# A change to a kernel

A Trainium2 kernel in raw Bass for eight cores. Each change is traced through the code before it is run; then its result is given, and at the end why.

## The inputs

The reference program's inputs, by name, type and shape, before any split over the cores:

~~~text
L0_attn_hidden_states: float32 [2, 512, 512]
L0_attn_w_qa: float32 [512, 192]
L0_attn_g_qa: float32 [192]
L0_attn_w_qb: float32 [192, 6144]
L0_attn_w_kva: float32 [512, 128]
L0_attn_g_kva: float32 [64]
L0_attn_w_kvb: float32 [64, 8192]
L0_attn_w_o: float32 [4096, 512]
L0_ffn_lora_A: float32 [8, 16, 512]
L0_ffn_lora_B: float32 [8, 512, 16]
L0_ffn_W: float32 [512, 512]
L0_ffn_bias: float32 [512]
L0_ffn_lora_weights: float32 [8]
L0_c: float32 [2, 512]
L0_wmod: float32 [512, 3072]
~~~

## The kernel

This version passes the check below. Parts that the changes do not touch are left out, as marked.

~~~python
from contextlib import ExitStack
import numpy as np
import concourse.bass as bass
from concourse import mybir
CORES = 8
B, S, H = 2, 512, 512
NH = 32
QR, KVR, RD, ND, VD = 192, 64, 64, 128, 128
P = 128
KT = S // P
HC = H // P
QRB = QR - P
LAT = QR + KVR + RD
WQ_COLS = QR + KVR
GH = 4
G = NH // GH
SECTIONS = 6
SCALING = (ND + RD) ** -0.5
EPS_LN, EPS_RMS = 1e-5, 1e-6
SHIFT_A, SCALE_A, GATE_A, SHIFT_B, SCALE_B, GATE_B = range(SECTIONS)
WARM_UP = 16
KEEP_WARM = 3
KEEP_WARM_EARLY = 4
KEEP_WARM_LATE = 5
PIECES = (slice(0, H // 2), slice(H // 2, 3 * H // 4), slice(3 * H // 4, H))
T_LAG = 3
WO_LAG = 7
O_LAG = 10
PROBS = 6
RAW_WQ = 3
WO_RING = 6
W_RING = 4
EARLY_ABSORB = 4
ABSORBED_IN = {3: 4, 5: 5, 11: 6, 15: 7}
GATE_A_AT, GATE_B_AT = 6, 19
GATE_STEPS = (7, 10, 14), (20, 22, 27)
SUM_AT = {GATE_A: 0, SHIFT_B: 1, GATE_B: 2, SCALE_B: 0}
SUMMED_IN = {GATE_A: (-2, -1, 0, 0), SHIFT_B: (10, 11, 11, 12), GATE_B: (15, 15, 18, 18), SCALE_B: (23, 26, 30, 31)}
def build(nc, x, c_col, w_lat, g_lat_q, g_lat_k, wq_pack, rope_pack, wv_pack, wo_pack, w_mod,
          lora_a, lora_b, lora_w, w_ffn, bias, ident_in, rope_q, rope_k, out):
    fp32 = mybir.dt.float32
    f32r = mybir.dt.float32r
    ALU = mybir.AluOpType
    ACT = mybir.ActivationFunctionType
    AX_X = mybir.AxisListType.X
    ctx = ExitStack()
    with ctx:
        def sb(name, shape, dt=fp32, where=ctx):
            return where.enter_context(nc.sbuf_tensor(name, shape, dt))
        def sem(name):
            return ctx.enter_context(nc.semaphore(name))
        ident = sb("ident", [P, P])
        x_own = sb("x_own", [P, H])
        ropeq = sb("ropeq", [P, 2, RD])
        ropek = sb("ropek", [P, 2, KT, RD])
        gq = sb("gq", [P, 2])
        gk = sb("gk", [P, KVR])
        bias_b = sb("bias_b", [P, H])
        c_in = sb("c_in", [P, HC])
        e_col = sb("e_col", [P, HC])
        s_col = sb("s_col", [P, HC])
        ones = sb("ones", [P, P])
        mod_col = sb("mod_col", [P, 4, HC])
        stats = sb("stats", [P, KT, 6])
        mv = sb("mv", [P, KT, 2])
        sd = sb("sd", [P, KT])
        rs = sb("rs", [P, KT])
        shift = sb("shift", [P, KT])
        table = sb("table", [P, 1])
        eps_ln = sb("eps_ln", [P, 1])
        wm = sb("wm", [P, HC, H])
        mod_sum = sb("mod_sum", [P, 3, H])
        gates = sb("gates", [P, 2, H])
        kt_hi = sb("kt_hi", [P, S], f32r)
        kt_lo = sb("kt_lo", [P, S], f32r)
        kc = sb("kc", [P, KT, P], f32r)
        qa_hi = sb("qa_hi", [P, P], f32r)
        qa_lo = sb("qa_lo", [P, P], f32r)
        qb_hi = sb("qb_hi", [P, P], f32r)
        qb_lo = sb("qb_lo", [P, P], f32r)
        wq_in = sb("wq_in", [P, RAW_WQ, GH, WQ_COLS])
        rope_in = sb("rope_in", [P, RAW_WQ, 2, GH, RD])
        wh = sb("wh", [P, W_RING, 2, GH, P], f32r)
        wl = sb("wl", [P, W_RING, GH, P], f32r)
        first = ExitStack()
        x_rest = sb("x_rest", [P, KT - 1, H], where=first)
        xn = sb("xn", [P, KT, H], where=first)
        h_t = sb("h_t", [P, HC, S], where=first)
        w_l = sb("w_l", [P, HC, LAT], where=first)
        kp = sb("kp", [P, KT, P], where=first)
        k_raw = sb("k_raw", [P, KT, RD], where=first)
        k_rot = sb("k_rot", [P, KT, RD], where=first)
        sq_k = sb("sq_k", [P, KT, KVR], where=first)
        first.close()
        pt_hi = sb("pt_hi", [P, 2, KT, GH, P], f32r)
        pt_lo = sb("pt_lo", [P, 2, KT, GH, P], f32r)
        q_tok = sb("q_tok", [P, 2 * P])
        ssq = sb("ssq", [P, 1 + KT])
        nrm = sb("nrm", [P, 1 + KT])
        rms = sb("rms", [P, 1 + KT])
        qs = sb("qs", [P, GH, P])
        q_cos = sb("q_cos", [P, GH, RD])
        q_sin = sb("q_sin", [P, GH, RD])
        q_hi = sb("q_hi", [P, 2, GH * P], f32r)
        q_lo = sb("q_lo", [P, 2, GH * P], f32r)
        neg_max = sb("neg_max", [P, PROBS])
        row_sum = sb("row_sum", [P, PROBS])
        row_rec = sb("row_rec", [P, PROBS])
        x_sb = sb("x_sb", [P, GH * P])
        wv_in = sb("wv_in", [P, 2, GH, VD])
        v_hi = sb("v_hi", [P, 2, GH * P], f32r)
        v_lo = sb("v_lo", [P, 2, GH * P], f32r)
        wo_in = sb("wo_in", [P, 2, GH, H])
        early_mod = ExitStack()
        wm_a = sb("wm_a", [P, 2, HC, H], where=early_mod)
        early_mod.close()
        wo_hi = sb("wo_hi", [P, WO_RING, H], f32r)
        wo_lo = sb("wo_lo", [P, WO_RING, H], f32r)
        lora_a_sb = sb("lora_a_sb", [P, HC, P])
        lora_b_sb = sb("lora_b_sb", [P, H])
        lora_w_sb = sb("lora_w_sb", [P, 1])
        w_ffn_sb = sb("w_ffn_sb", [P, HC, H])
        lora_h = sb("lora_h", [P, P])
        late = ExitStack()
        x2 = sb("x2", [P, H], where=late)
        xn2 = sb("xn2", [P, H], where=late)
        h2 = sb("h2", [P, HC, P], where=late)
        y = sb("y", [P, H], where=late)
        late.close()
        probs = sb("probs", [P, PROBS, S])
        ps = [ctx.enter_context(nc.psum_tensor(f"ps{i}", [P, S], fp32)) for i in range(8)]
        s_bank, t_bank, pv_bank, q_bank, v_bank, o_bank = ps[0:2], ps[2:4], ps[4], ps[5], ps[6], ps[7]
        turn_bank, q_lat_bank, mod_bank = ps[0:4], ps[4], ps[5]
        kv_bank, kt_bank = (ps[6], ps[2]), ps[0:2]
        ld_c, ld_ident, ld_lat_q, ld_lat_k, ld_rope, ld_gain, ld_bias, ld_lora, ld_ffn, stored = (
            sem(n) for n in ("ld_c", "ld_ident", "ld_lat_q", "ld_lat_k", "ld_rope", "ld_gain", "ld_bias", "ld_lora", "ld_ffn",
                             "stored"))
        ld_x = [sem(f"ld_x{t}") for t in range(KT)]
        ld_mod = [[sem(f"ld_mod{s}_{k}") for k in range(HC)] for s in range(SECTIONS)]
        ld_wq, ld_rw, ld_wvo = ([sem(f"{n}{g}") for g in range(G)] for n in ("ld_wq", "ld_rw", "ld_wvo"))
        dve_step, pool_step = sem("dve_step"), sem("pool_step")
        ones_ready, e_ready, silu_ready, shift_ready, var_ready, sd_ready, xn_act, xn_dve, turned, mod_done, mod_ready = (
            sem(n) for n in ("ones_ready", "e_ready", "silu_ready", "shift_ready", "var_ready", "sd_ready", "xn_act", "xn_dve",
                             "turned", "mod_done", "mod_ready"))
        own_modulated, rest_act, rest_dve = (sem(n) for n in ("own_modulated", "rest_act", "rest_dve"))
        q_lat_done, kv_done, q_squared, k_squared, q_nrm, k_nrm, q_tok_ready, kp_ready, kc_ready = (
            sem(n) for n in ("q_lat_done", "kv_done", "q_squared", "k_squared", "q_nrm", "k_nrm",
                             "q_tok_ready", "kp_ready", "kc_ready"))
        scale_act, scale_added = sem("scale_act"), sem("scale_added")
        scale_summed, k_rope_copied, k_roped = (sem(n) for n in ("scale_summed", "k_rope_copied", "k_roped"))
        q_lat_turned, k_turned, qlat_hi, qlat_lo, kt_hi_ready, kt_lo_ready = (
            sem(n) for n in ("q_lat_turned", "k_turned", "qlat_hi", "qlat_lo", "kt_hi_ready", "kt_lo_ready"))
        absorbed, w_hi_ready, w_lo_ready, rope_hi_ready, rope_lo_ready = (
            sem(n) for n in ("absorbed", "w_hi_ready", "w_lo_ready", "rope_hi_ready", "rope_lo_ready"))
        q_done, q_copied, q_roped, qt_done, q_hi_ready, q_lo_ready = (
            sem(n) for n in ("q_done", "q_copied", "q_roped", "qt_done", "q_hi_ready", "q_lo_ready"))
        s_done, max_ready, exp_done, rec_ready, normed, normed_dve, t_done, t_hi_ready, t_lo_ready = (
            sem(n) for n in ("s_done", "max_ready", "exp_done", "rec_ready", "normed", "normed_dve", "t_done", "t_hi_ready",
                             "t_lo_ready"))
        pv_done, x_ready, v_done, v_hi_ready, v_lo_ready, wo_hi_ready, wo_lo_ready, o_done = (
            sem(n) for n in ("pv_done", "x_ready", "v_done", "v_hi_ready", "v_lo_ready", "wo_hi_ready", "wo_lo_ready",
                             "o_done"))
        chunk_summed = sem("chunk_summed")
        mod2_ready = sem("mod2_ready")
        o_half, w_ffn_gated = sem("o_half"), sem("w_ffn_gated")
        wo_lo_dve, gate_size = sem("wo_lo_dve"), sem("gate_size")
# ... lines 167 to 174 left out
        def slots():
            return range(NH)
        def tokens(t):
            return x_own[:, :] if t == 0 else x_rest[:, t - 1, :]
        def group_in(g):
            return g if 0 <= g < G else None
        def absorb_bank(g):
            return (o_bank, t_bank[1], o_bank, v_bank)[g] if g < EARLY_ABSORB else v_bank
        def key_half(k):
            tiles = slice(2 * k, 2 * k + 2)
            return tiles, slice(2 * k * P, 2 * (k + 1) * P), kv_bank[k][:, 0:2 * P].rearrange("p (t d) -> p t d", d=P)
        def copied_before(i):
            return 2 if GATE_B_AT < i else 0
        def on_vector(i):
            return i >= WO_LAG and i % GH == GH - 1
        def split_on_vector(m):
            return m in (NH - 5, NH - 3, NH - 1)
        def wo_split_by(m):
            before = sum(split_on_vector(n) for n in range(m + 1))
            return (wo_lo_dve, before) if split_on_vector(m) else (wo_lo_ready, m + 1 - before)
        def ffn_bank(k):
            return (t_bank[1], pv_bank, v_bank)[k][:, 0:PIECES[k].stop - PIECES[k].start]
        def queries_by(g):
            return g + 2 if g >= 0 else 0
        def query_part(g, half):
            heads = slice(2 * half, 2 * half + 2) if g == 0 else slice(0, GH)
            return (half + 1 if g == 0 else queries_by(g), heads, slice(heads.start * P, heads.stop * P),
                    q_lat_bank if g == 0 and half else q_bank)
        def values_of(g):
            return v_hi[:, g % 2, :], v_lo[:, g % 2, :]
        def normed_by(i):
            before = sum(on_vector(n) for n in range(i + 1))
            return (normed_dve, before) if on_vector(i) else (normed, i + 1 - before)
        def wait_count(eng, semaphore, count):
            if count > 0:
                eng.wait_ge(semaphore, count)
        @block.sync
        def _(sp):
            def load_wq(g):
                if g >= RAW_WQ:
                    sp.wait_ge(absorbed, g - RAW_WQ + 1)
                    sp.wait_ge(rope_lo_ready, 2 * (g - RAW_WQ + 1))
                sp.dma_start(wq_in[:, g % RAW_WQ], wq_pack[g]).then_inc(ld_wq[g], 16)
                sp.dma_start(rope_in[:, g % RAW_WQ], rope_pack[g]).then_inc(ld_rw[g], 16)
            def load_wo(g):
                if g >= 2:
                    sp.wait_ge(v_done, g - 1)
                    sp.wait_ge(wo_lo_ready, GH * (g - 1))
                sp.dma_start(wv_in[:, g % 2], wv_pack[g]).then_inc(ld_wvo[g], 16)
                sp.dma_start(wo_in[:, g % 2], wo_pack[g]).then_inc(ld_wvo[g], 16)
            def load_mod(section, sections_before):
                wait_count(sp, mod_summed, sections_before)
                for k in range(HC):
                    sp.dma_start(wm[:, k, :], w_mod[section, :, k, :]).then_inc(ld_mod[section][k], 16)
# ... lines 229 to 241 left out
            sp.dma_start(ropek[:, :, :, :], rope_k).then_inc(ld_rope, 16)
            sp.dma_start(ropeq[:, :, :], rope_q).then_inc(ld_rope, 16)
            load_mod(GATE_A, 0)
            for g in range(1, RAW_WQ):
                load_wq(g)
            load_wq(3)
            load_wo(0)
            load_wq(4)
            load_wo(1)
            for g in range(5, G):
                load_wq(g)
            for g in range(2, G):
                if g <= 4:
                    load_mod((SHIFT_B, GATE_B, SCALE_B)[g - 2], g + 1)
                load_wo(g)
                if g == 5:
                    sp.dma_start(bias_b[:, :], bias.partition_broadcast(P)).then_inc(ld_bias, 16)
                    sp.dma_start(lora_a_sb[:, :, :], lora_a).then_inc(ld_lora, 16)
                    sp.dma_start(lora_b_sb[:, :], lora_b).then_inc(ld_lora, 16)
                    sp.dma_start(lora_w_sb[:, :], lora_w).then_inc(ld_lora, 16)
                    sp.dma_start(w_ffn_sb[:, :, :], w_ffn).then_inc(ld_ffn, 16)
            for k, cols in enumerate(PIECES):
                sp.wait_ge(y_ready, k + 1)
                sp.dma_start(out[:, cols], y[:, cols]).then_inc(stored, 16)
            sp.wait_ge(stored, 16 * len(PIECES))
        @block.tensor
        def _(pe):
            mm = nc.tensor.matmul
            turn = nc.tensor.transpose
            def mod_columns(bank, col, place):
                for n in range(HC):
                    last = mm(bank[:, col + n:col + n + 1], mod_sum[:, place, n * P:(n + 1) * P], ones[:, 0:1],
                              start=True, stop=True)
                return last
            def mod_rows(bank, place):
                return mm(bank[:, :], ones[:, :], mod_sum[:, place, :], start=True, stop=True)
            def absorb(g):
                pe.wait_ge(ld_wq[g], 16)
                bank = absorb_bank(g)
                for h in range(GH):
                    mm(bank[:, h * P:h * P + KVR], wq_in[:, g % RAW_WQ, h, 0:P], wq_in[:, g % RAW_WQ, h, QR:WQ_COLS],
                       start=True, stop=True)
                for h in range(GH):
                    last = mm(bank[0:QRB, h * P + KVR:(h + 1) * P], wq_in[:, g % RAW_WQ, h, P:QR],
                              wq_in[:, g % RAW_WQ, h, QR:WQ_COLS], start=True, stop=True)
                last.then_inc(absorbed, 1)
            def query(g, half=0):
                _, heads, cols, bank = query_part(g, half)
                pe.wait_ge(w_hi_ready, 2 * (g + 1))
                pe.wait_ge(w_lo_ready, 2 * (g + 1))
                pe.wait_ge(rope_hi_ready, g + 1)
                pe.wait_ge(rope_lo_ready, 2 * (g + 1))
                if g == 0:
                    pe.wait_ge(qlat_hi, 2)
                    pe.wait_ge(qlat_lo, 2)
                else:
                    pe.wait_ge(q_lo_ready, queries_by(g - 1))
                hi_a = wh[:, g % W_RING, 0, heads].rearrange("p h d -> p (h d)")
                lo_a = wl[:, g % W_RING, heads].rearrange("p h d -> p (h d)")
                hi_lo_b = wh[:, g % W_RING, 1, heads].rearrange("p h d -> p (h d)")
                mm(bank[:, cols], qa_lo[:, :], hi_a, start=True, stop=False)
                mm(bank[:, cols], qa_hi[:, :], lo_a, start=False, stop=False)
                mm(bank[:, cols], qb_lo[:, :], hi_lo_b, start=False, stop=False)
                mm(bank[:, cols], qb_hi[:, :], hi_lo_b, start=False, stop=False)
                mm(bank[:, cols], qa_hi[:, :], hi_a, start=False, stop=True).then_inc(q_done, 1)
            def turn_query(g, half=0):
                count, heads, _, bank = query_part(g, half)
                pe.wait_ge(q_roped, count)
                for h in range(heads.start, heads.stop):
                    last = turn(bank[:, h * P:(h + 1) * P], qs[:, h, :], ident[:, :])
                last.then_inc(qt_done, 1)
            def keep_warm(count, bank=o_bank):
                for _ in range(count):
                    mm(bank[:, 0:P], ones[:, :], ones[:, :], start=True, stop=True)
            def key_latents(t):
                for c in range(HC):
                    last = mm(kv_bank[t // 2][:, t % 2 * P:(t % 2 + 1) * P], h_t[:, c, t * P:(t + 1) * P], w_l[:, c, QR:LAT],
                              start=(c == 0), stop=(c == HC - 1))
                if t % 2:
                    last.then_inc(kv_done, 1)
            def turn_keys(k):
                pe.wait_ge(kp_ready, k + 1)
                pe.wait_ge(k_roped, k + 1)
                for t in range(2):
                    last = turn(kt_bank[k][:, t * P:(t + 1) * P], kp[:, 2 * k + t, :], ident[:, :])
                last.then_inc(k_turned, 1)
            pe.wait_ge(ones_ready, 1)
            keep_warm(WARM_UP)
            pe.wait_ge(ld_ident, 16)
            def turn_tokens(t):
                pe.wait_ge(xn_act if t < 2 else xn_dve, t + 1 if t < 2 else t - 1)
                for c in range(HC):
                    last = turn(turn_bank[c][:, t * P:(t + 1) * P], xn[:, t, c * P:(c + 1) * P], ident[:, :])
                last.then_inc(turned, 1)
            turn_tokens(0)
            keep_warm(KEEP_WARM_EARLY)
            pe.wait_ge(scale_act, HC)
            pe.wait_ge(scale_added, 1)
            for n in range(HC // 2):
                cols = slice(n * P, (n + 1) * P)
                for k, part in enumerate((mod_sum[:, 0, cols], wm_a[:, 0, 2, cols], wm_a[:, 0, 3, cols])):
                    mm(mod_bank[:, n:n + 1], part, ones[:, 0:1], start=(k == 0), stop=(k == HC - 2))
            pe.wait_ge(scale_summed, 2)
            for n in range(HC // 2, HC):
                mm(mod_bank[:, n:n + 1], mod_sum[:, 0, n * P:(n + 1) * P], ones[:, 0:1], start=True, stop=True)
            keep_warm(KEEP_WARM)
            pe.wait_ge(mod_summed, 2)
            mod_columns(mod_bank, HC, 1).then_inc(mod_done, 1)
            keep_warm(KEEP_WARM)
            pe.wait_ge(ld_lat_q, 16)
            for c in range(HC):
                pe.wait_ge(own_modulated, c + 1)
                last = mm(q_lat_bank[:, 0:QR], h_t[:, c, 0:P], w_l[:, c, 0:QR], start=(c == 0), stop=(c == HC - 1))
            last.then_inc(q_lat_done, 1)
            pe.wait_ge(ld_lat_k, 16)
            key_latents(0)
            for t in range(1, KT):
                turn_tokens(t)
            absorb(0)
            pe.wait_ge(q_tok_ready, 1)
            for j in range(2):
                last = turn(q_bank[:, j * P:(j + 1) * P], q_tok[:, j * P:(j + 1) * P], ident[:, :])
            last.then_inc(q_lat_turned, 1)
            pe.wait_ge(rest_act, 2)
            pe.wait_ge(rest_dve, 2)
            for t in range(1, KT):
                key_latents(t)
            query(0, 0)
            query(0, 1)
            turn_keys(0)
            absorb(1)
            turn_query(0, 0)
            turn_keys(1)
            turn_query(0, 1)
            def scores(i):
                g, h = divmod(i, GH)
                new_queries = h == 0 or (g == 0 and h == 2)
                count = query_part(g, h // 2)[0]
                if new_queries:
                    pe.wait_ge(q_hi_ready, count)
                if i == 0:
                    pe.wait_ge(kt_lo_ready, 1)
# ... lines 384 to 387 left out
                if new_queries:
                    pe.wait_ge(q_lo_ready, count)
                mm(bank[:, :], q_lo[:, g % 2, cols], kt_hi[:, :], start=False, stop=False)
                if i == 0:
                    pe.wait_ge(kt_lo_ready, 2)
                mm(bank[:, :], q_hi[:, g % 2, cols], kt_lo[:, :], start=False, stop=True).then_inc(s_done, 1)
            def turn_probs(i):
                pe.wait_ge(*normed_by(i))
                if i == 1:
                    pe.wait_ge(w_lo_ready, 2 * 2)
                wait_count(pe, t_lo_ready, i - 1)
                for j in range(KT):
                    last = turn(t_bank[i % 2][:, j * P:(j + 1) * P], probs[:, i % PROBS, j * P:(j + 1) * P], ident[:, :])
                last.then_inc(t_done, 1)
            def weigh_latents(g, part):
                if part is pt_hi:
                    pe.wait_ge(t_hi_ready, GH * (g + 1))
                    if g == 0:
                        pe.wait_ge(kc_ready, 2)
                    wait_count(pe, x_ready, g)
                else:
                    pe.wait_ge(t_lo_ready, GH * (g + 1))
                for j in range(KT):
                    last = mm(pv_bank[:, :], kc[:, j, :], part[:, g % 2, j].rearrange("p h q -> p (h q)"),
                              start=(part is pt_hi and j == 0), stop=(part is pt_lo and j == KT - 1))
                last.then_inc(pv_half if part is pt_hi else pv_done, 1)
            def values(g):
                pe.wait_ge(ld_wvo[g], 32)
                pe.wait_ge(x_ready, g + 1)
                wait_count(pe, v_lo_ready, g)
                wait_count(pe, w_lo_ready, 2 * min(G, EARLY_ABSORB + g + 2))
                wait_count(pe, extra_copied, copied_before(GH * (g + 2) + 1))
                for h in range(GH):
                    cols = slice(h * P, (h + 1) * P)
                    last = mm(v_bank[:, cols], wv_in[:, g % 2, h, :], x_sb[:, cols], start=True, stop=True)
                last.then_inc(v_done, 1)
# ... lines 424 to 436 left out
            def project_last_group():
# ... lines 438 to 440 left out
                for k in range(2):
                    pe.wait_ge(exp_done, NH)
                    half = slice(k * H // 2, (k + 1) * H // 2)
                    for h in range(GH):
                        m = NH - GH + h
                        pe.wait_ge(*wo_split_by(m))
                        cols, r = slice(h * P, (h + 1) * P), m % WO_RING
                        bank = s_bank[k][:, 0:H // 2]
                        mm(bank, lo[:, cols], wo_hi[:, r, half], start=(h == 0), stop=False)
                        mm(bank, hi[:, cols], wo_lo[:, r, half], start=False, stop=False)
                        last = mm(bank, hi[:, cols], wo_hi[:, r, half], start=False, stop=(h == GH - 1))
                    last.then_inc(o_half, 1)
            for i in slots():
# ... lines 454 to 527 left out
        def _(dve):
            v = nc.vector
            chain = [0]
            def link(ins):
                chain[0] += 1
                ins.then_inc(dve_step, 1)
                dve.wait_ge(dve_step, chain[0])
            dve.wait_ge(ones_ready, 2)
            dve.wait_ge(e_ready, 1)
            link(v.tensor_scalar(e_col[:, :], e_col[:, :], 1.0, None, ALU.add))
            link(v.reciprocal(e_col[:, :], e_col[:, :]))
            v.tensor_tensor(s_col[:, :], c_in[:, :], e_col[:, :], ALU.mult).then_inc(silu_ready, 1)
            def sum_chunk(place, rows, k, cols=slice(0, H)):
                total = mod_sum[:, place, cols]
                if k == 0:
                    return v.tensor_scalar(total, rows, s_col[:, 0:1], None, ALU.mult)
                return v.scalar_tensor_tensor(total, rows, s_col[:, k:k + 1], total, ALU.mult, ALU.add)
            def norm_tokens(n):
                tiles = (range(1), range(1, KT))[n]
                for t in tiles:
                    dve.wait_ge(ld_x[t], 16)
                    last = v.bn_stats(stats[:, t, :], tokens(t))
                link(last)
                for t in tiles:
                    last = v.bn_aggr(mv[:, t, :], stats[:, t, :])
                last.then_inc(var_ready, 1)
            def norm_scales(n):
                part = (slice(0, 1), slice(1, KT))[n]
                dve.wait_ge(var_ready, n + 1)
                dve.wait_ge(sd_ready, n + 1)
                link(v.reciprocal(rs[:, part], sd[:, part]))
                v.scalar_tensor_tensor(shift[:, part], mv[:, part, 0], -1.0, rs[:, part], ALU.mult,
                                       ALU.mult).then_inc(shift_ready, 1)
            norm_tokens(0)
            norm_scales(0)
            dve.wait_ge(silu_ready, 1)
            for section, place, first_col, done in ((SCALE_A, 0, H // 2, scale_summed), (SHIFT_A, 1, 0, mod_summed)):
                width = (H - first_col) // 2
                for k in range(HC):
                    dve.wait_ge(ld_mod[section][k], 16)
                    for n in range(2):
                        cols = slice(first_col + n * width, first_col + (n + 1) * width)
                        if k > 0:
                            dve.wait_ge(dve_step, chain[0] - 1)
                        last = sum_chunk(place, wm_a[:, place, k, cols], k, cols)
                        if k < HC - 1:
                            last.then_inc(dve_step, 1)
                            chain[0] += 1
                        else:
                            last.then_inc(done, 1)
                            dve.wait_ge(dve_step, chain[0])
            norm_tokens(1)
            norm_scales(1)
            dve.wait_ge(shift_ready, 2)
            for t in range(2, KT):
                v.tensor_scalar(xn[:, t, :], tokens(t), mv[:, t, 0:1], rs[:, t:t + 1],
                                ALU.subtract, ALU.mult).then_inc(xn_dve, 1)
            def absorbed_low(g):
                dve.wait_ge(w_hi_ready, 2 * (g + 1))
                bank = absorb_bank(g)
                parts = bank[:, :].rearrange("p (h a d) -> p a h d", a=2, d=KVR)
                v.tensor_tensor(wl[:, g % W_RING, :, 0:KVR], parts[:, 0], wh[:, g % W_RING, 0, :, 0:KVR].bitcast(fp32),
                                ALU.subtract).then_inc(w_lo_ready, 1)
                v.tensor_tensor(wh[QRB:P, g % W_RING, 1, :, 0:KVR], parts[0:QRB, 1],
                                wh[0:QRB, g % W_RING, 1, :, 0:KVR].bitcast(fp32), ALU.subtract).then_inc(w_lo_ready, 1)
            def rope_query(g, which=0):
                count, heads, _, _ = query_part(g, which)
                dve.wait_ge(q_copied, count)
                def by_head(table):
                    return table.unsqueeze(1).broadcast_to((P, heads.stop - heads.start, table.shape[1]))
                half = RD // 2
                v.tensor_tensor(q_cos[:, heads, :], qs[:, heads, KVR:P], by_head(ropeq[:, 0, :]), ALU.mult)
                v.tensor_tensor(q_sin[:, heads, 0:half], qs[:, heads, KVR + half:P], by_head(ropeq[:, 1, 0:half]),
                                ALU.mult)
                link(v.tensor_tensor(q_sin[:, heads, half:RD], qs[:, heads, KVR:KVR + half],
                                     by_head(ropeq[:, 1, half:RD]), ALU.mult))
                v.tensor_tensor(qs[:, heads, KVR:P], q_cos[:, heads, :], q_sin[:, heads, :], ALU.add).then_inc(q_roped, 1)
            def query_low(g, half=0):
                count, _, cols, bank = query_part(g, half)
                dve.wait_ge(q_hi_ready, count)
                v.tensor_tensor(q_lo[:, g % 2, cols], bank[:, cols], q_hi[:, g % 2, cols].bitcast(fp32),
                                ALU.subtract).then_inc(q_lo_ready, 1)
            def sum_sections(i):
                for n, (section, summed_in) in enumerate(SUMMED_IN.items()):
                    for k in range(HC):
                        if summed_in[k] != i:
                            continue
                        dve.wait_ge(ld_mod[section][k], 16)
                        if k == 0 and section == SCALE_B:
                            dve.wait_ge(gate_ready, 1)
                        if k > 0:
                            dve.wait_ge(chunk_summed, (HC - 1) * n + k)
                        sum_chunk(SUM_AT[section], wm[:, k, :], k).then_inc(chunk_summed if k < HC - 1 else mod_summed, 1)
            dve.wait_ge(q_nrm, 1)
            link(v.tensor_scalar(nrm[:, 0:1], nrm[:, 0:1], QR ** -0.5 / SCALING, EPS_RMS / SCALING, ALU.mult, ALU.add))
            link(v.reciprocal(rms[:, 0:1], nrm[:, 0:1]))
            v.tensor_scalar(q_tok[:, 0:QR], q_lat_bank[:, 0:QR], rms[:, 0:1], None, ALU.mult)
            v.tensor_scalar(q_tok[:, QR:2 * P], q_lat_bank[:, P:QR], rms[:, 0:1], None,
                            ALU.mult).then_inc(q_tok_ready, 1)
            dve.wait_ge(turned, KT)
            dve.wait_ge(mod_ready, 2)
            for c in range(2):
                v.tensor_scalar(h_t[:, c, P:S], turn_bank[c][:, P:S], mod_col[:, 0, c:c + 1],
                                mod_col[:, 1, c:c + 1], ALU.mult, ALU.add).then_inc(rest_dve, 1)
            dve.wait_ge(mod_done, 1)
            sum_sections(-2)
            absorbed_low(0)
            for j, (hi, lo) in enumerate(((qa_hi, qa_lo), (qb_hi, qb_lo))):
                dve.wait_ge(qlat_hi, 2)
                v.scalar_tensor_tensor(lo[:, :], q_bank[:, j * P:(j + 1) * P], gq[:, j:j + 1], hi[:, :].bitcast(fp32),
                                       ALU.mult, ALU.subtract).then_inc(qlat_lo, 1)
            def norm_keys(k):
                tiles, _, lat = key_half(k)
                sums = slice(1 + 2 * k, 3 + 2 * k)
                dve.wait_ge(k_nrm, k + 1)
                link(v.tensor_scalar(nrm[:, sums], nrm[:, sums], KVR ** -0.5, EPS_RMS, ALU.mult, ALU.add))
                link(v.reciprocal(rms[:, sums], nrm[:, sums]))
                for t in range(2):
                    last = v.scalar_tensor_tensor(kp[:, 2 * k + t, 0:KVR], lat[:, t, 0:KVR],
                                                  rms[:, 1 + 2 * k + t:2 + 2 * k + t], gk[:, :], ALU.mult, ALU.mult)
                last.then_inc(kp_ready, 1)
            def keys_low(k):
                _, keys, _ = key_half(k)
                dve.wait_ge(kt_hi_ready, k + 1)
                v.tensor_tensor(kt_lo[:, keys], kt_bank[k][:, 0:2 * P], kt_hi[:, keys].bitcast(fp32),
                                ALU.subtract).then_inc(kt_lo_ready, 1)
            dve.wait_ge(ld_rope, 32)
            norm_keys(0)
            sum_sections(-1)
            norm_keys(1)
            rope_query(0, 0)
            keys_low(0)
            rope_query(0, 1)
            query_low(0, 0)
            keys_low(1)
            query_low(0, 1)
            def finish_gate(kind, step):
                gate, size = gates[:, kind, :], mod_sum[:, SUM_AT[(GATE_A, GATE_B)[kind]], :]
                if step == 0:
                    dve.wait_ge(gate_abs, kind + 1)
                    v.tensor_scalar(gate, (o_bank, v_bank)[kind][:, :], 0.0, 2.0, ALU.is_ge,
                                    ALU.mult).then_inc(extra_copied, 1)
                elif step == 1:
                    v.tensor_scalar(size, size, 0.25, None, ALU.max).then_inc(gate_size, 1)
                else:
                    dve.wait_ge(extra_copied, kind + 1)
                    dve.wait_ge(gate_size, kind + 1)
                    v.scalar_tensor_tensor(gate, gate, -1.0, size, ALU.add, ALU.mult).then_inc(gate_ready, 1)
            def finish_gates(i, steps):
                for kind in range(2):
                    for step in steps:
                        if GATE_STEPS[kind][step] == i:
                            finish_gate(kind, step)
            def normalise(i):
                b = i % PROBS
                dve.wait_ge(exp_done, i + 1)
                v.reciprocal(row_rec[:, b:b + 1], row_sum[:, b:b + 1]).then_inc(rec_ready, 1)
                if on_vector(i):
                    dve.wait_ge(rec_ready, i + 1)
                    v.tensor_scalar(probs[:, b, :], probs[:, b, :], row_rec[:, b:b + 1], None,
                                    ALU.mult).then_inc(normed_dve, 1)
            def probs_low(i):
                g, h = divmod(i, GH)
                dve.wait_ge(t_hi_ready, i + 1)
                v.tensor_tensor(pt_lo[:, g % 2, :, h, :], t_bank[i % 2][:, :].rearrange("p (j q) -> p j q", q=P),
                                pt_hi[:, g % 2, :, h, :].bitcast(fp32), ALU.subtract).then_inc(t_lo_ready, 1)
            def values_low(g):
                hi, lo = values_of(g)
                dve.wait_ge(v_hi_ready, g + 1)
                v.tensor_tensor(lo, v_bank[:, :], hi.bitcast(fp32), ALU.subtract).then_inc(v_lo_ready, 1)
            def wo_low(m):
                dve.wait_ge(wo_hi_ready, m + 1)
                v.tensor_tensor(wo_lo[:, m % WO_RING, :], wo_in[:, m // GH % 2, m % GH, :],
                                wo_hi[:, m % WO_RING, :].bitcast(fp32), ALU.subtract).then_inc(wo_lo_dve, 1)
# ... lines 702 to 737 left out
            dve.wait_ge(o_done, NH - GH)
            link(v.tensor_tensor(x2[:, :], o_bank[:, :], gates[:, 0, :], ALU.mult))
            link(v.tensor_tensor(x2[:, :], x2[:, :], x_own[:, :], ALU.add))
            halves = [slice(k * H // 2, (k + 1) * H // 2) for k in range(2)]
            for k, cols in enumerate(halves):
# ... lines 743 to 748 left out
                dve.wait_ge(dve_step, chain[0])
                v.tensor_tensor(x2[:, cols], x2[:, cols], y[:, cols], ALU.add).then_inc(x2_ready, 1)
            dve.wait_ge(x2_ready, 2)
            link(v.bn_stats(stats[:, 1, :], x2[:, halves[1]]))
            v.bn_aggr(mv[:, 0, :], stats[:, 0:2, :].rearrange("p k s -> p (k s)")).then_inc(var2_ready, 1)
            dve.wait_ge(sd2_ready, 1)
            link(v.reciprocal(rs[:, 0:1], sd[:, 0:1]))
            for k in range(2):
                cols = slice(k * H // 2, (k + 1) * H // 2)
                v.tensor_scalar(xn2[:, cols], x2[:, cols], mv[:, 0, 0:1], rs[:, 0:1], ALU.subtract,
                                ALU.mult).then_inc(xn2_ready, 1)
            dve.wait_ge(turned2, 1)
            dve.wait_ge(mod2_ready, 2)
            for c in range(2):
                v.tensor_scalar(h2[:, c, :], s_bank[0][:, c * P:(c + 1) * P], mod_col[:, 2, c:c + 1],
                                mod_col[:, 3, c:c + 1], ALU.mult, ALU.add).then_inc(h2_dve, 1)
            dve.wait_ge(gate_ready, 2)
            dve.wait_ge(lora_b_ready, 1)
            v.tensor_tensor(lora_b_sb[:, :], lora_b_sb[:, :], gates[:, 1, :], ALU.mult).then_inc(lora_b_ready, 1)
            dve.wait_ge(xb_ready, 1)
            for k, cols in enumerate(PIECES):
                dve.wait_ge(ffn_done, k + 1)
                v.tensor_tensor(y[:, cols], ffn_bank(k), x2[:, cols], ALU.add).then_inc(y_ready, 1)
        @block.scalar
        def _(act):
            a = nc.scalar
            act.wait_ge(ld_c, 16)
            a.activation(e_col[:, :], c_in[:, :], ACT.Exp, scale=-1.0).then_inc(e_ready, 1)
            def deviations(n):
                part = (slice(0, 1), slice(1, KT))[n]
                act.wait_ge(var_ready, n + 1)
                a.activation(sd[:, part], mv[:, part, 1], ACT.Sqrt, bias=eps_ln[:, :]).then_inc(sd_ready, 1)
            def norm_tile(n):
                act.wait_ge(shift_ready, n + 1)
                a.activation(xn[:, n, :], tokens(n), ACT.Identity, scale=rs[:, n:n + 1],
                             bias=shift[:, n:n + 1]).then_inc(xn_act, 1)
            def modulate(chunks, cols, done):
                for c in chunks:
                    a.activation(h_t[:, c, cols], turn_bank[c][:, cols], ACT.Identity, scale=mod_col[:, 0, c:c + 1],
                                 bias=mod_col[:, 1, c:c + 1]).then_inc(done, 1)
            deviations(0)
            norm_tile(0)
            act.wait_ge(silu_ready, 1)
            for k in range(HC):
                act.wait_ge(ld_mod[SCALE_A][k], 16)
                rows = wm_a[:, 0, k, 0:H // 2]
                a.activation(rows, rows, ACT.Copy, scale=s_col[:, k:k + 1]).then_inc(scale_act, 1)
            act.wait_ge(mod_done, 1)
            a.activation(mod_col[:, 0, :], mod_bank[:, 0:HC], ACT.Identity, bias=ones[:, 0:1]).then_inc(mod_ready, 1)
            a.activation(mod_col[:, 1, :], mod_bank[:, HC:2 * HC], ACT.Copy).then_inc(mod_ready, 1)
            act.wait_ge(turned, 1)
            act.wait_ge(mod_ready, 2)
            modulate(range(0, 2), slice(0, P), own_modulated)
            deviations(1)
            modulate(range(2, HC), slice(0, P), own_modulated)
            norm_tile(1)
            def rope_high(g):
                act.wait_ge(ld_rw[g], 16)
                wait_count(act, q_done, queries_by(g - W_RING))
                a.activation(wh[:, g % W_RING, :, :, KVR:P], rope_in[:, g % RAW_WQ], ACT.Copy).then_inc(rope_hi_ready, 1)
            def absorbed_high(g):
                act.wait_ge(absorbed, g + 1)
                wait_count(act, q_done, queries_by(g - W_RING))
                bank = absorb_bank(g)
                parts = bank[:, :].rearrange("p (h a d) -> p a h d", a=2, d=KVR)
                a.activation(wh[:, g % W_RING, 0, :, 0:KVR], parts[:, 0], ACT.Copy).then_inc(w_hi_ready, 1)
                a.activation(wh[0:QRB, g % W_RING, 1, :, 0:KVR], parts[0:QRB, 1], ACT.Copy).then_inc(w_hi_ready, 1)
            def copy_query(g, half=0):
                count, heads, cols, bank = query_part(g, half)
                act.wait_ge(q_done, count)
                wait_count(act, qt_done, queries_by(g - 1))
                a.activation(qs[:, heads, :], bank[:, cols].rearrange("p (h d) -> p h d", d=P),
                             ACT.Copy).then_inc(q_copied, 1)
            def query_high(g, half=0):
                count, _, cols, bank = query_part(g, half)
                act.wait_ge(qt_done, count)
                wait_count(act, s_done, GH * (g - 1))
                a.activation(q_hi[:, g % 2, cols], bank[:, cols], ACT.Copy).then_inc(q_hi_ready, 1)
            act.wait_ge(q_lat_done, 1)
            a.activation(kp[:, 0:2, :].rearrange("p t d -> p (t d)")[:, 0:QR], q_lat_bank[:, 0:QR], ACT.Square, accum_out=ssq[:, 0:1]).then_inc(q_squared, 1)
            act.wait_ge(q_squared, 1)
            a.activation(nrm[:, 0:1], ssq[:, 0:1], ACT.Sqrt).then_inc(q_nrm, 1)
            rope_high(0)
            act.wait_ge(turned, KT)
            modulate(range(2, HC), slice(P, S), rest_act)
            absorbed_high(0)
            act.wait_ge(ld_gain, 32)
            act.wait_ge(q_lat_turned, 1)
            for j, hi in enumerate((qa_hi, qb_hi)):
                a.activation(hi[:, :], q_bank[:, j * P:(j + 1) * P], ACT.Identity,
                             scale=gq[:, j:j + 1]).then_inc(qlat_hi, 1)
            def square_keys(k):
                tiles, _, lat = key_half(k)
                sums = slice(1 + 2 * k, 3 + 2 * k)
                act.wait_ge(kv_done, k + 1)
                a.activation(k_raw[:, tiles, :], lat[:, :, KVR:P], ACT.Copy).then_inc(k_rope_copied, 1)
                for t in range(2):
                    col = 1 + 2 * k + t
                    a.activation(sq_k[:, 2 * k + t, :], lat[:, t, 0:KVR], ACT.Square,
                                 accum_out=ssq[:, col:col + 1]).then_inc(k_squared, 1)
                act.wait_ge(k_squared, 2 * (k + 1))
                a.activation(nrm[:, sums], ssq[:, sums], ACT.Sqrt).then_inc(k_nrm, 1)
            def keys_high(k):
                _, keys, _ = key_half(k)
                act.wait_ge(k_turned, k + 1)
                a.activation(kt_hi[:, keys], kt_bank[k][:, 0:2 * P], ACT.Copy).then_inc(kt_hi_ready, 1)
            square_keys(0)
            square_keys(1)
            copy_query(0, 0)
            keys_high(0)
            copy_query(0, 1)
            rope_high(1)
            query_high(0, 0)
            keys_high(1)
            query_high(0, 1)
            absorbed_high(1)
            a.activation(table[:, :], gq[:, 0:1], ACT.Exp)
            def split_wo(m):
                if m % GH == 0:
                    act.wait_ge(ld_wvo[m // GH], 32)
                wait_count(act, o_done, m - WO_RING + 1)
                a.activation(wo_hi[:, m % WO_RING, :], wo_in[:, m // GH % 2, m % GH, :], ACT.Copy).then_inc(wo_hi_ready, 1)
            def copy_weighed(g):
                act.wait_ge(pv_done, g + 1)
                wait_count(act, v_done, g)
                a.activation(x_sb[:, :], pv_bank[:, :], ACT.Copy).then_inc(x_ready, 1)
            def values_high(g):
                act.wait_ge(v_done, g + 1)
                wait_count(act, o_done, GH * (g - 1))
                a.activation(values_of(g)[0], v_bank[:, :], ACT.Copy).then_inc(v_hi_ready, 1)
            def probs_high(i):
                g, h = divmod(i, GH)
                act.wait_ge(t_done, i + 1)
                if h == 0:
                    wait_count(act, pv_done, g - 1)
                a.activation(pt_hi[:, g % 2, :, h, :], t_bank[i % 2][:, :].rearrange("p (j q) -> p j q", q=P),
                             ACT.Copy).then_inc(t_hi_ready, 1)
# ... lines 886 to 943 left out
        def _(pool):
            gp = nc.gpsimd
            chain = [0]
            def link(ins):
                chain[0] += 1
                ins.then_inc(pool_step, 1)
                pool.wait_ge(pool_step, chain[0])
# ... lines 951 to 954 left out
            pool.wait_ge(scale_act, 2)
            gp.tensor_tensor(total, part[0], part[1], ALU.add).then_inc(scale_added, 1)
            def rope_low(g):
                pool.wait_ge(rope_hi_ready, g + 1)
                raw = rope_in[:, g % RAW_WQ]
                gp.tensor_tensor(wl[:, g % W_RING, :, KVR:P], raw[:, 0], wh[:, g % W_RING, 0, :, KVR:P].bitcast(fp32),
                                 ALU.subtract).then_inc(rope_lo_ready, 1)
                pool.wait_ge(rope_lo_ready, 2 * g + 1)
                gp.tensor_tensor(wh[QRB:P, g % W_RING, 1, :, KVR:P], raw[QRB:P, 1],
                                 wh[QRB:P, g % W_RING, 1, :, KVR:P].bitcast(fp32), ALU.subtract).then_inc(rope_lo_ready, 1)
                pool.wait_ge(rope_lo_ready, 2 * g + 2)
            def rope_keys(k):
                tiles, _, _ = key_half(k)
                half = RD // 2
                pool.wait_ge(k_rope_copied, k + 1)
                gp.tensor_tensor(kp[:, tiles, KVR:P], k_raw[:, tiles, :], ropek[:, 0, tiles, :], ALU.mult)
                gp.tensor_tensor(k_rot[:, tiles, 0:half], k_raw[:, tiles, half:RD], ropek[:, 1, tiles, 0:half], ALU.mult)
                link(gp.tensor_tensor(k_rot[:, tiles, half:RD], k_raw[:, tiles, 0:half], ropek[:, 1, tiles, half:RD],
                                      ALU.mult))
                gp.tensor_tensor(kp[:, tiles, KVR:P], kp[:, tiles, KVR:P], k_rot[:, tiles, :],
                                 ALU.add).then_inc(k_roped, 1)
            rope_low(0)
            pool.wait_ge(ld_rope, 32)
# ... lines 978 to 985 left out
            def wo_low(m):
                pool.wait_ge(wo_hi_ready, m + 1)
                gp.tensor_tensor(wo_lo[:, m % WO_RING, :], wo_in[:, m // GH % 2, m % GH, :],
                                 wo_hi[:, m % WO_RING, :].bitcast(fp32), ALU.subtract).then_inc(wo_lo_ready, 1)
# ... lines 990 to 1007 left out
            pool.wait_ge(ld_bias, 16)
            link(gp.tensor_tensor(bias_b[:, :], bias_b[:, :], gates[:, 1, :], ALU.mult))
            pool.wait_ge(ld_ffn, 16)
            for c in range(HC):
                gp.tensor_tensor(w_ffn_sb[:, c, :], w_ffn_sb[:, c, :], gates[:, 1, :], ALU.mult).then_inc(w_ffn_gated, 1)
            pool.wait_ge(xn2_ready, 2)
            gp.tensor_tensor(x2[:, :], x2[:, :], bias_b[:, :], ALU.add).then_inc(xb_ready, 1)
def rope_tables():
    exponent = np.arange(0, RD, 2, dtype=np.float32) / np.float32(RD)
    inv_freq = np.float32(1.0) / np.power(10000.0, exponent.astype(np.float64)).astype(np.float32)
    angle = np.outer(np.arange(S, dtype=np.float32), inv_freq).astype(np.float32).astype(np.float64)
    cos = np.concatenate([np.cos(angle)] * 2, -1)
    sin = np.concatenate([-np.sin(angle), np.sin(angle)], -1)
    return np.stack([cos, sin]).reshape(2, KT, P, RD).transpose(2, 0, 1, 3).astype(np.float32)
def kernel(**inputs):
    import concourse.bacc as bacc
    from concourse.bass_utils import run_bass_kernel_spmd as run
    a = {name[3:]: np.asarray(value) for name, value in inputs.items()}
    def by_partition(w):
        return w.reshape(-1, P, w.shape[-1]).swapaxes(0, 1)
    w_qb = a["attn_w_qb"].reshape(QR, G, GH, ND + RD)
    w_kvb = a["attn_w_kvb"].reshape(KVR, G, GH, ND + VD)
    rows = np.r_[0:QR, P:QR]
    nope_t = w_qb[..., :ND].transpose(1, 3, 2, 0)
    w_k_t = w_kvb[..., :ND].transpose(1, 3, 2, 0)
    rope = w_qb[rows, :, :, ND:].reshape(2, P, G, GH, RD).transpose(2, 1, 0, 3, 4)
    w_v = w_kvb[np.r_[0:KVR, 0:KVR], :, :, ND:].transpose(1, 0, 2, 3)
    g_qa = a["attn_g_qa"]
    lora_w = a["ffn_lora_weights"]
    shared = {
        "w_lat": by_partition(np.concatenate([a["attn_w_qa"], a["attn_w_kva"]], 1)),
        "g_lat_q": np.stack([g_qa[:P], np.tile(g_qa[P:], 2)], 1),
# ... lines 1040 to 1057 left out
    for core in range(CORES):
# ... lines 1059 to 1069 left out
    args = [nc.dram_tensor(name, value.shape, mybir.dt.from_np(value.dtype), kind="ExternalInput").ap()
            for name, value in in_maps[0].items()]
    out = nc.dram_tensor("out", (P, H), mybir.dt.float32, kind="ExternalOutput").ap()
# ... lines 1073 to 1076 left out
~~~

## The check

Each version is built for the chip and then run in the instruction-level simulator with its race detector on. The run must end, and the outputs must be finite and agree with the reference within bounds. A version can fail by a data race, a semaphore race, a deadlock, NaN or inf, wrong values, a read of memory that it has not written, or a refusal by the build. The simulator fills memory that was never written with NaN and refuses most reads of bytes that still belong to an earlier tile. The race detector takes semaphore waits and drains, with what follows from them, as order. Queue order serves between TensorE's matmuls and transposes, except in the row-tile case below; on another engine it does not order a compute instruction's write after an earlier compute instruction's read, whatever the distance. It also counts as data races, when nothing orders them, two engines on one PSUM bank and 32-partition quadrant, reads included; two matmuls from different row tiles of one tiling mode into one bank and quadrant; and two Pool instructions in which different Q7 cores both read or both write the same 16 partitions, the cores being counted from each operand's start partition. A wait on an engine's compute instruction covers its earlier compute instructions. Most reads of SBUF or PSUM bytes last written under another tensor's name are refused, padding included.

## Change 1, to the kernel above

~~~diff
--- before.py
+++ after.py
@@ -99,7 +99,6 @@
         nrm = sb("nrm", [P, 1 + KT])
         rms = sb("rms", [P, 1 + KT])
         qs = sb("qs", [P, GH, P])
-        q_cos = sb("q_cos", [P, GH, RD])
         q_sin = sb("q_sin", [P, GH, RD])
         q_hi = sb("q_hi", [P, 2, GH * P], f32r)
         q_lo = sb("q_lo", [P, 2, GH * P], f32r)
@@ -306,6 +305,7 @@
                 mm(bank[:, cols], qa_hi[:, :], hi_a, start=False, stop=True).then_inc(q_done, 1)
             def turn_query(g, half=0):
                 count, heads, _, bank = query_part(g, half)
+                pe.wait_ge(q_copied, count)
                 pe.wait_ge(q_roped, count)
                 for h in range(heads.start, heads.stop):
                     last = turn(bank[:, h * P:(h + 1) * P], qs[:, h, :], ident[:, :])
@@ -591,17 +591,18 @@
                 v.tensor_tensor(wh[QRB:P, g % W_RING, 1, :, 0:KVR], parts[0:QRB, 1],
                                 wh[0:QRB, g % W_RING, 1, :, 0:KVR].bitcast(fp32), ALU.subtract).then_inc(w_lo_ready, 1)
             def rope_query(g, which=0):
-                count, heads, _, _ = query_part(g, which)
-                dve.wait_ge(q_copied, count)
+                count, heads, cols, bank = query_part(g, which)
+                dve.wait_ge(q_done, count)
+                wait_count(dve, qt_done, queries_by(g - 1))
+                raw = bank[:, cols].rearrange("p (h d) -> p h d", d=P)
                 def by_head(table):
                     return table.unsqueeze(1).broadcast_to((P, heads.stop - heads.start, table.shape[1]))
                 half = RD // 2
-                v.tensor_tensor(q_cos[:, heads, :], qs[:, heads, KVR:P], by_head(ropeq[:, 0, :]), ALU.mult)
-                v.tensor_tensor(q_sin[:, heads, 0:half], qs[:, heads, KVR + half:P], by_head(ropeq[:, 1, 0:half]),
-                                ALU.mult)
-                link(v.tensor_tensor(q_sin[:, heads, half:RD], qs[:, heads, KVR:KVR + half],
-                                     by_head(ropeq[:, 1, half:RD]), ALU.mult))
-                v.tensor_tensor(qs[:, heads, KVR:P], q_cos[:, heads, :], q_sin[:, heads, :], ALU.add).then_inc(q_roped, 1)
+                v.tensor_tensor(q_sin[:, heads, 0:half], raw[:, :, KVR + half:P], by_head(ropeq[:, 1, 0:half]), ALU.mult)
+                link(v.tensor_tensor(q_sin[:, heads, half:RD], raw[:, :, KVR:KVR + half], by_head(ropeq[:, 1, half:RD]),
+                                     ALU.mult))
+                link(v.tensor_tensor(raw[:, :, KVR:P], raw[:, :, KVR:P], by_head(ropeq[:, 0, :]), ALU.mult))
+                v.tensor_tensor(qs[:, heads, KVR:P], raw[:, :, KVR:P], q_sin[:, heads, :], ALU.add).then_inc(q_roped, 1)
             def query_low(g, half=0):
                 count, _, cols, bank = query_part(g, half)
                 dve.wait_ge(q_hi_ready, count)
@@ -817,7 +818,7 @@
                 count, heads, cols, bank = query_part(g, half)
                 act.wait_ge(q_done, count)
                 wait_count(act, qt_done, queries_by(g - 1))
-                a.activation(qs[:, heads, :], bank[:, cols].rearrange("p (h d) -> p h d", d=P),
+                a.activation(qs[:, heads, 0:KVR], bank[:, cols].rearrange("p (h d) -> p h d", d=P)[:, :, 0:KVR],
                              ACT.Copy).then_inc(q_copied, 1)
             def query_high(g, half=0):
                 count, _, cols, bank = query_part(g, half)
~~~

### Trace

1. The diff, hunk by hunk.
 - Declarations: the SBUF tensor `q_cos` `[P, GH, RD]` fp32 goes, 1024 B per partition.
 - `turn_query`: gains `pe.wait_ge(q_copied, count)` ahead of the `q_roped` wait.
 - `rope_query`: waits on `q_done` and `qt_done` in place of `q_copied`. It reads `raw`, a view of the query's PSUM bank, multiplies the rope columns in place there, and writes `qs[:, heads, KVR:P]`.
 - `copy_query`: narrows from 128 columns per head to `0:KVR`, for both `qs` and the bank.

2. Space and names. `q_cos` is used only inside `rope_query`, and every printed use there is removed. Later tensors move down by 1024 B, a multiple of any element size here. The `first`/`early_mod`/`late` stacks are overlays, so might an overlay now meet a different neighbour? `first` closes before `pt_hi`, and its tensors lie over `pt_hi`, `pt_lo`, `q_tok` and onward. Sizes in bytes per partition:
 - `first`: x_rest 6144, xn 8192, h_t 8192, w_l 4·320·4 = 5120, kp 2048, k_raw 1024, k_rot 1024, sq_k 1024, together 32768.
 - `pt_hi` and `pt_lo`: 2·4·4·128·4 = 16384 each, together 32768.
 The overlay ends exactly where `pt_lo` ends, before `q_tok`, so the removal does not shift it against anything. `early_mod` and `late` both start after `q_cos`, and so do the tensors they overlay. They move together, which leaves their overlap unchanged.

3. Operand rules for the new instructions. `v.tensor_tensor(q_sin..., raw[:, :, KVR + half:P], by_head(...))` has one PSUM input and one SBUF input, so it keeps to the limit of one PSUM tensor input. `v.tensor_tensor(raw[:, :, KVR:P], raw[:, :, KVR:P], by_head(...))` writes fp32 into PSUM, a 4-byte dtype, which VectorE may do. The final add takes `raw` from PSUM and `q_sin` from SBUF. The shapes match: for g = 0 `heads` is 2 long, `cols` is 256 wide and `raw` is `[128, 2, 128]`; for g ≥ 1 `raw` is `[128, 4, 128]`. No refusal appears here.

4. Ordering inside `rope_query`. The two `q_sin` products read rope columns 64:128 of each head, and the in-place product then overwrites them. Could that write race with the earlier reads? The second product is wrapped in `link`, whose `dve.wait_ge(dve_step, chain[0])` covers it and the earlier one. The in-place product is linked too, so the add reads finished data. The element-for-element in-place pattern uses the same offset for input and output.

5. Reuse of `qs` and `q_sin`. The DVE used to reach `qs` only after `q_copied`, which itself followed `qt_done`. Now `wait_count(dve, qt_done, queries_by(g - 1))` stands in.
 - g = 0: `queries_by(-1)` is 0, so no wait is emitted; nothing earlier used `qs`.
 - g = 1: `queries_by(0)` = 2, so both halves of group 0 have been transposed.
 - g = 7: `queries_by(6)` = 8.
 The previous transposes have read `qs`, and they followed `q_roped`, hence the add that read `q_sin`. That closes the write-after-read.

6. `turn_query` now reads ACT's columns 0:64 and DVE's columns 64:128 of `qs`. It waits for both `q_copied` and `q_roped` at `count`, so both writers have finished. Its transpose into the same bank also follows both engines' accesses. ACT writes only `0:KVR` and DVE only `KVR:P`, so the two writers of `qs` are disjoint. No byte of `qs` is read unwritten.

7. Deadlock: is there a new cycle? `rope_query(g)` needs `q_done` and the transposes of g − 1. ACT's copy already had those same two waits. PE's extra wait is on ACT's copy, whose own two waits are on earlier PE work. No cycle shows in the printed lines.

8. The bank itself. Does anything now keep ACT and DVE apart on it? Take group 0, half 0: `query_part(0, 0)` returns count 1, heads 0:2, columns 0:256, `q_bank` = `ps[5]`.
 - ACT: `act.wait_ge(q_done, 1)`, no `qt_done` wait (count 0), then the activation reads `ps[5]` over all 128 partitions.
 - DVE: `dve.wait_ge(q_done, 1)`, no `qt_done` wait, then three products, one of them writing `ps[5]`, and an add that reads it.
 Both waits are met by the same increment, on the last matmul of `query(0, 0)`.

9. Could an indirect order exist? The printed DVE sequence before `rope_query(0, 0)` is `norm_keys(0)`, `sum_sections(-1)`, `norm_keys(1)`. The last of these waits `k_nrm` ≥ 2, which comes from `square_keys(1)`. On ACT that instruction stands just before `copy_query(0, 0)`, so it says nothing about the copy. `sum_sections(-1)` waits on a load and `chunk_summed`. The first DVE wait that follows ACT's copy is `kt_hi_ready` in `keys_low(0)`, after the rope. In the other direction, `copy_query(0, 0)` waits on nothing that DVE signals after its bank accesses. The accesses are unordered both ways.

10. The columns differ, 0:64 against 64:128 of each head, but that does not separate them. The Trainium skill's PSUM page says that two engines on the same bank and 32-partition quadrant collide, reads against reads included and at disjoint columns too. The removed `dve.wait_ge(q_copied, count)` was the line that ordered DVE's rope products after ACT's copy. The check counts exactly this as a data race.

11. Remaining places. `rope_query(0, 1)` against `copy_query(0, 1)` uses `ps[4]`. There DVE first waits `kt_hi_ready` ≥ 1, from `keys_high(0)`, which ACT issues before `copy_query(0, 1)`; this pair is unordered too. For g ≥ 1 both again start from `q_done`; their call sites are left out, but the group 0 fault does not need them. The left-out line ranges are not used.

12. Weighing. Space, shapes, values and progress hold. The missing order between ACT's copy and DVE's rope products on `ps[5]` is present on every schedule, in the first query half, before any output exists. The forecast is that the race detector reports a PSUM bank conflict between ScalarE and VectorE there.

Verdict before the run: it fails with a data race (chance of passing: 3 in 100).

### Result

The version failed with a data race.

~~~text
PsumBankConflict: PSUM bank conflict (core 0): DVE READ(ps5) and the earlier Activation READ(ps5) both use PSUM bank 5, partitions 0-31, and nothing orders them: the earlier instruction is Activation instruction #33 and engine DVE is only synchronized with Activation instructions through #32.
Prior Instruction I-1811 : ACT Activation wait:S[q_done]>=1 out=[dt.float32@qs_set:[[512, 128], [128, 2], [1, 64]]] in=[dt.float32@ps5_set:[[512, 128], [128, 2], [1, 64]], 0, 1, 0] func=ActivationFunctionType.Copy  update:S[q_copied]++1
Current Instruction I-1319 : DVE TensorTensor wait:S[q_done]>=1 out=[dt.float32@q_sin_set:[[256, 128], [64, 2], [1, 32]]] in=[dt.float32@ps5_set+96:[[512, 128], [128, 2], [1, 32]], dt.float32@ropeq_set+64:[[128, 128], [0, 2], [1, 32]]] op=AluOpType.mult 
~~~

## Trying a fix

Steps 8 to 10 found this fault. Activation #33 (I-1811) is `copy_query(0, 0)` reading `ps5`; DVE's I-1319, at `ps5_set+96`, is the first `q_sin` product. Both wait only for `q_done` >= 1. Every `rope_query` needs `q_copied` back.

~~~diff
--- before.py
+++ after.py
@@ -593,6 +593,5 @@
             def rope_query(g, which=0):
                 count, heads, cols, bank = query_part(g, which)
-                dve.wait_ge(q_done, count)
-                wait_count(dve, qt_done, queries_by(g - 1))
+                dve.wait_ge(q_copied, count)
                 raw = bank[:, cols].rearrange("p (h d) -> p h d", d=P)
                 def by_head(table):
~~~

Waiting for `q_copied` puts each rope after ScalarE's bank read, on `ps[5]`, on `ps[4]` and in later groups. That copy itself waited for `q_done` and `qt_done`, so both removed waits still follow from it. The transpose and `query_high` stay behind `q_roped`. The old version had this wait at the same place, so no cycle is added. What remains is a fault in left-out lines or in the in-place PSUM product; both look unlikely. Chance of passing: 93 in 100.

The patched version passed the check.

The pass confirms that ordering DVE behind `q_copied` removes the bank conflict and leaves the check nothing else to report; the patched version was not run on a chip. This is a cure. It gives up the overlap of ScalarE's copy with DVE's products, while `q_cos` stays gone. The cause's "Every `rope_query`" holds for group 0; for g ≥ 1 the call sites are left out. The `q_copied` wait in `turn_query` is now redundant.

## Why change 1 failed

The deciding rule is that two engines may not use one PSUM bank and 32-partition quadrant unordered, reads and disjoint columns included. It comes from the check's text and the Trainium skill's PSUM page. Before the change, DVE's rope products read only SBUF, from `qs`, and began after `q_copied`, so DVE stayed out of the bank while ScalarE copied it.

A chip could be harmed too: when the accesses overlap, that page gives mostly wrong read data and status 1004, while a write that collides only with a read, as DVE's in-place product would here, landed intact (not run here).

The trace in hindsight. The forecast before the first run was right, and steps 8 to 10 decided it. One clause in step 2 is false: the tensors of `first` do not lie over `q_tok` and onward. The same step's sizes put their end at the end of `pt_lo`, so its conclusion holds. The recount agrees: 1024 B for `q_cos`, 32768 B for `first` and for the two `pt` tensors, and `queries_by` values 0, 2 and 8. The first result settles the bank conflict at group 0, half 0, on `q_bank`. The second pair, named in step 11 on `ps[4]`, was not reported by that run; the patched version does not have it, because the same restored line orders it. Step 11 marks the call sites for g ≥ 1 as left out and does not rest on them.

To carry over. When a VectorE input moves from an SBUF copy back to the PSUM bank that ScalarE copies from, check that a wait still orders the two engines on that bank, even if both only read and their columns differ.
